# A change to a kernel

A Trainium2 kernel in raw Bass. Each change is traced through the code before it is run; then its result is given, and at the end why.

## The inputs

From the reference program:

~~~python
kernel_name = 'mk_recurrent_d2_jaxref_r8_93f330'
~~~

The reference program's inputs, by name, type and shape:

~~~text
L0_attn_x: float32 [32, 256, 128]
L0_attn_ln1_g: float32 [2, 128]
L0_attn_ln1_b: float32 [2, 128]
L0_attn_ln2_g: float32 [2, 128]
L0_attn_ln2_b: float32 [2, 128]
L0_attn_wq: float32 [2, 128, 128]
L0_attn_bq: float32 [2, 128]
L0_attn_wk: float32 [2, 128, 128]
L0_attn_bk: float32 [2, 128]
L0_attn_wv: float32 [2, 128, 128]
L0_attn_bv: float32 [2, 128]
L0_attn_wo: float32 [2, 128, 128]
L0_attn_w1: float32 [2, 128, 512]
L0_attn_b1: float32 [2, 512]
L0_attn_w2: float32 [2, 512, 128]
L0_ffn_router_w: float32 [64, 128]
L0_ffn_w_gate: float32 [64, 128, 96]
L0_ffn_w_up: float32 [64, 128, 96]
L0_ffn_w_down: float32 [64, 96, 128]
L0_ffn_ws_gate_up: float32 [128, 192]
L0_ffn_ws_down: float32 [96, 128]
L1_attn_Wq: float32 [128, 128]
L1_attn_bq: float32 [128]
L1_attn_Wk: float32 [2, 128, 128]
L1_attn_bk: float32 [2, 128]
L1_attn_Wv: float32 [2, 128, 128]
L1_attn_bv: float32 [2, 128]
L1_attn_Wo: float32 [128, 128]
L1_attn_bo: float32 [128]
L1_attn_ln_g: float32 [128]
L1_attn_ln_b: float32 [128]
L1_ffn_gate_w: float32 [128, 32]
L1_ffn_shared_gate_w: float32 [128, 256]
L1_ffn_shared_up_w: float32 [128, 256]
L1_ffn_shared_down_w: float32 [256, 128]
L1_ffn_routed_gate_w: float32 [32, 128, 256]
L1_ffn_routed_up_w: float32 [32, 128, 256]
L1_ffn_routed_down_w: float32 [32, 256, 128]
~~~

## The kernel

This version passes the check below. Parts that the changes do not touch are left out, as marked.

~~~python
from contextlib import ExitStack
import concourse.bass as bass
from concourse import mybir
F32 = mybir.dt.float32
BF16 = mybir.dt.bfloat16
I32 = mybir.dt.int32
U32 = mybir.dt.uint32
ALU = mybir.AluOpType
ACT = mybir.ActivationFunctionType
X_AXIS = mybir.AxisListType.X
P = 128
C = 128
B = 32
S = 256
TOK = B * S
NT = TOK // P
TPU = S // P
HALF = B // 2
HT = NT // 2
DEPTH = 2
HEADS = 2
# ... lines 22 to 24 left out
E1, F1 = 32, 256
LH, LD = 16, 8
NP = 5 * C
XW = C + E0
EPT = E0 // HALF
SORTED_TILES = NT + E1
IN_FLIGHT = 4
PER_LOAD = 2
EPS = 1e-5
GELU = 1.702
NEG = -1e30
# ... lines 36 to 54 stand in the diff
            return ctx.enter_context(nc.sbuf_tensor(name, shape, dt))
        def sem(name):
            return ctx.enter_context(nc.semaphore(name))
        def sems(stage, names):
            return {n: sem(f"{stage}_{n}") for n in names}
        ps = ctx.enter_context(nc.psum_tensor("ps", [P, 8, 512], F32))
# ... lines 61 to 63 left out
        X = sb("X", [P, NT, C])
# ... lines 65 to 67 left out
        W0 = sb("W0", [P, DEPTH, 1536])
# ... lines 69 to 87 left out
        ROW = sb("ROW", [P, DEPTH * C + NP + C])
        ROT = sb("ROT", [P, 2 * S])
        CST = sb("CST", [P, NCST])
# ... lines 91 to 93 left out
        WS = sb("WS", [P, E0 + 2 * F0])
        WSD = sb("WSD", [F0, C])
        W1 = sb("W1", [P, 1568])
        MHALF = sb("MHALF", [P, 4])
        MHALF4 = sb("MHALF4", [P, 4 * TPU])
# ... lines 99 to 101 left out
        PHALF = sb("PHALF", [P, 1])
# ... lines 103 to 113 left out
        mv = sb("mv", [P, 2, TPU, 2])
        ve = sb("ve", [P, 2, TPU])
        rs = sb("rs", [P, 2, TPU])
# ... lines 117 to 130 left out
        with nc.Block() as block:
            @block.sync
            def _(sp):
                for g in range(2):
                    sp.dma_start(xin[:, g, :, :], x_t[:, HT * g:HT * g + TPU, :]).then_inc(in_sem[g], 16)
                sp.dma_start(COL[:, :], cols).then_inc(ld_first, 16)
                for dst, src in ((WS, ws), (ROT, rot), (ROW, rows), (WSD, wsd)):
                    sp.dma_start(dst[:, :], src).then_inc(ld_w, 16)
                sp.dma_start(W1[:, :], w1).then_inc(ld_late, 16)
            @block.scalar
            def _(act):
                act.dma_start(CST[:, 0:C_BLK], cst[:, 0:C_BLK]).then_inc(ld_first, 16)
                act.dma_start(W0[:, 0, :], w0[:, 0:1536]).then_inc(ld_w, 16)
                act.dma_start(CST[:, C_BLK:], cst[:, C_BLK:]).then_inc(ld_w, 16)
                act.dma_start(W0[:, 1, :], w0[:, 1536:3072]).then_inc(ld_late, 16)
            @block.gpsimd
            def _(pool):
                pool.memset(zero[:, :], 0.0)
                pool.memset(MHALF[:, 0:2], -0.5)
                pool.memset(MHALF[:, 2:4], EPS)
                pool.memset(MHALF4[:, :], -0.5)
                pool.memset(EPS4[:, :], EPS)
                pool.memset(PHALF[:, :], 0.5)
        LAYER = ["stats1", "z1", "zT1", "xl1", "qkv", "qk_sb", "scores", "mx", "probs", "pT", "pT_sb",
                 "pv", "attT", "wo", "stats2", "z2", "zT2", "xl2", "hid", "hT", "y", "xout"]
        layer_sems = sems("layer", LAYER)
        def by_tile(ap):
            return ap.rearrange("p (t c) -> p t c", t=TPU)
        pb = [ps[:, n, :] for n in range(8)]
# ... lines 160 to 177 left out
        def body_tensor(pe, s, i, l, att, ffn, x):
# ... lines 179 to 206 left out
            def scores(g):
                pe.wait_ge(s["qk_sb"], n + g + 1)
                if ffn:
                    pe.wait_ge(s["hT"], FC * (n - 2 + g) + FC)
                for t in range(TPU):
                    for h in range(HEADS):
                        d = slice(h * DH, (h + 1) * DH)
                        last = pe.matmul(pb[2 * g + h][:, t * S:(t + 1) * S], qk[d, g, 0, t * P:(t + 1) * P],
                                         qk[d, g, 1, :], start=True, stop=True)
                last.then_inc(s["scores"], 1)
            def prob_transposes(g):
                for h in range(HEADS):
                    pe.wait_ge(s["probs"], HEADS * (n + g) + h + 1)
# ... lines 220 to 223 left out
                    last.then_inc(s["pT"], 1)
            def attention(g):
                pe.wait_ge(s["pT_sb"], HEADS * (n + g) + HEADS)
                for k in range(TPU):
                    for h in range(HEADS):
                        d = slice(h * DH, (h + 1) * DH)
                        last = pe.matmul(pb[2 * g][d, 0:S], v[:, g, k, d], pT[:, g, h, k, :],
                                         start=(k == 0), stop=(k == TPU - 1))
                last.then_inc(s["pv"], 1)
            def project(g):
                pe.wait_ge(s["attT"], n + g + 1)
                for t in range(TPU):
                    for h in range(HEADS):
                        d = slice(h * DH, (h + 1) * DH)
                        last = pe.matmul(pb[2 * g + h][:, (1 - h) * S + t * C:(1 - h) * S + (t + 1) * C],
                                         attT[d, g, t * P:(t + 1) * P], wo[d, :], start=True, stop=True)
                last.then_inc(s["wo"], 1)
# ... lines 241 to 284 left out
        def z1_affine(act, s, i, l):
            for g in range(2):
                act.wait_ge(s["zT1"], pair(i, l) + g + 1)
                act.activation(zT1[:, g, :], pb[7 - l][:, g * S:(g + 1) * S], ACT.Identity, bias=col(l, B1),
                               scale=col(l, G1)).then_inc(s["xl1"], 1)
        def body_scalar(act, s, i, l, att, ffn, x):
# ... lines 291 to 296 left out
            def affine2(g):
                act.wait_ge(s["zT2"], n - 2 + g + 1)
                act.activation(zT2[:, g, :], pb[6][:, g * S:(g + 1) * S], ACT.Identity, bias=col(l, B2),
                               scale=col(l, G2)).then_inc(s["xl2"], 1)
            def probs(g):
                act.wait_ge(s["mx"], n + g + 1)
                for h in range(HEADS):
                    for t in range(TPU):
                        last = act.activation(pr[:, g, h, t, :], pb[2 * g + h][:, t * S:(t + 1) * S], ACT.Exp,
                                              bias=nmx[:, g, h * TPU + t:h * TPU + t + 1],
# ... lines 307 to 432 left out
        lg = early([P, 2, TPU, E0])
# ... lines 434 to 454 left out
        part = early([E0, CAP, 4])
# ... lines 456 to 783 left out
        carrier = sb("carrier", [P, EPT + 1])
# ... lines 785 to 789 left out
        def stage2():
# ... lines 791 to 797 left out
            with nc.Block() as block:
# ... lines 799 to 828 left out
                def _(pool):
# ... lines 830 to 871 left out
                    pool.tensor_scalar(W0[:, 1, 1024:1536], W0[:, 1, 1024:1536], 1.0 / GELU, None, ALU.mult)\
                        .then_inc(scaled, 1)
# ... lines 874 to 882 left out
                def _(pe):
                    class x:
# ... lines 885 to 889 left out
                        def rows(pe, i):
# ... lines 891 to 898 left out
                        def middle(pe, i, part):
                            if part == 0:
                                x.rows(pe, i)
                                return
                            pe.wait_ge(s["xeT"], i + 1)
                            pe.wait_ge(wg_in, 16 * (i + 1))
                            for j in range(EP):
                                for h in range(2):
                                    half = slice(h * CAP, (h + 1) * CAP)
                                    last = pe.matmul(pb[6][half, j * 2 * F0:(j + 1) * 2 * F0], xeT[:, j, half],
                                                     wg[:, 2 * j + h, :], start=True, stop=True)
                            last.then_inc(s["eg"], 1)
# ... lines 911 to 915 left out
                        def late(pe, i):
                            pe.wait_ge(s["ehT"], i + 1)
                            pe.wait_ge(wd_in, 16 * (i + 1))
                            for j in range(EP):
                                for h in range(2):
                                    half = slice(h * CAP, (h + 1) * CAP)
                                    last = pe.matmul(pb[7][half, j * C:(j + 1) * C], heT[:, j, half],
                                                     wdn[:, 2 * j + h, :], start=True, stop=True)
                            last.then_inc(s["ey"], 1)
                        def front(pe, i):
                            if isinstance(i, int) and i == HALF:
                                return
                            for g in range(2):
                                pe.wait_ge(s["z1"], base + 2 * i + g + 1)
# ... lines 930 to 939 left out
                    pe.wait_ge(scaled, 1)
                    bodies(pe, lambda i, att=True, ffn=True, front=True: body_tensor(pe, s, i, 1, att, ffn, x))
                @block.scalar
                def _(act):
# ... lines 944 to 974 left out
                def _(dve):
# ... lines 976 to 1018 left out
        TE = sb("TE", [1, SORTED_TILES // IN_FLIGHT + 1, 2 * IN_FLIGHT], I32)
        PT = 2 * TPU
        W_WO, W_GATE, W_SG, W_SU, W_SD = 640, 768, 800, 1056, 1312
        def stage3():
# ... lines 1023 to 1029 stand in the diff
            we1_in = sem("mx_we1")
            rb = [late([P, 2, TPU * ROWW]).rearrange("p g (t c) -> p g t c", t=TPU),
                  sb("rb", [P, 2, TPU * ROWW])[:, :, :].rearrange("p g (t c) -> p g t c", t=TPU)]
            n2, rn = late([P, 2, NG]), late([P, 2, NG])
            st, mv = (late([P, 2, TPU * n]).rearrange("p g (t n) -> p g t n", t=TPU) for n in (6, 2))
            ve, nm, rs, nr = (late([P, 2, TPU]) for _ in range(4))
            stA, mvA = late([P, PT, 6]), late([P, PT, 2])
            veA, nmA, rsA, nrA, th, sc, sl, eid = (late([P, PT]) for _ in range(8))
            tef = late([P, 1])
            ca = [late([P, E1]) for _ in range(2)]
            end = [late([P, E1]) for _ in range(2)]
            end_of, new, dg, base, pages = (late([P, E1]) for _ in range(5))
# ... lines 1042 to 1048 stand in the diff
            oh = sb("mx_oh", [P, 2, PT, E1], BF16)
            ix = [sb(f"ix{m}", [P, PT], I32) for m in range(2)]
            carrier = sb("carrier1", [P, 4])
            qkp = [sb(f"qkp{g}", [P, TPU, 3 * C]) for g in range(2)]
# ... lines 1053 to 1058 left out
            n_w = E1 * 768 // HALF
            at = [E1 * 768 - 4 * PT * C]
            xi, gv = ([carve(big[:, :], at, [P, PT, C]) for _ in range(2)] for _ in range(2))
            qT = qk[:, :, 0, :]
            stt_ = [qk[:, g, 1, 0:C] for g in range(2)]
# ... lines 1064 to 1070 stand in the diff
            half, other = slice(0, S), slice(S, 2 * S)
            logit_bank = pb[7][:, S:S + PT * E1].rearrange("p (t e) -> p t e", t=PT)
            rank_bank = pb[6][:, S:S + PT * E1].rearrange("p (t e) -> p t e", t=PT)
            count_bank = pb[6][:, S + PT * E1:S + PT * E1 + E1]
            x1_flat = X[:, :, :].rearrange("p t c -> p (t c)")
            def pair_tiles(i):
                return bass.ds(PT * i, PT)
            class Step:
# ... lines 1079 to 1088 left out
                def placed_ahead(self, lag):
                    return not self.known or self.ahead[lag] > 0
# ... lines 1091 to 1098 left out
            with nc.Block() as block:
                @block.sync
                def _(sp):
                    def load(j, m):
                        sp.dma_start(xi[m], x_t[:, pair_tiles(j), :]).then_inc(ld[m], 16)
                        sp.dma_start(gv[m], ffn0_t[:, pair_tiles(j), :]).then_inc(ld[m], 16)
                    def rows(k):
                        m = k.m
                        if k.placed_ahead(0):
                            for g in range(2):
                                sp.wait_ge(placed[m][g], 16 * TPU * k.ahead[0])
                        sp.dma_start(rb[m][:, :, :, R_X1:R_S1].rearrange("p g t c -> p (g t) c"),
                                     X[:, pair_tiles(k.i), :]).then_inc(row_in[m], 16)
# ... lines 1112 to 1125 left out
                    for m in range(2):
                        sp.wait_ge(row_in[m], 8 * HALF)
                        for g in range(2):
                            sp.wait_ge(placed[m][g], 8 * TPU * HALF)
                @block.gpsimd
                def _(pool):
                    pool.memset(carrier[:, :], 0.0)
# ... lines 1133 to 1163 stand in the diff
                            for g in range(2):
                                pool.wait_ge(placed[m][g], 16 * TPU * k.ahead[-1])
                        pool.tensor_copy(rb[m][:, :, :, R_KEY].rearrange("p g t -> p (g t)"),
                                         CST[:, bass.ds(C_TOKV + PT * (k.i - 1), PT)])
                    def place(k, g):
                        p, m, r = k.i - 2, k.m, k.ahead[-2]
                        pool.wait_ge(s["idx"], p + 1)
                        pool.wait_ge(row_in[m], 16 * (r + 1))
                        pool.wait_ge(s["xs"], p + 1)
                        pool.wait_ge(s["sh"], 2 * p + g + 1)
                        pool.wait_ge(s["s1"], 2 + 2 * p + g + 1)
                        pool.tensor_tensor(carrier[:, g:g + 1], carrier[:, 2:3], carrier[:, 3:4], ALU.add)
                        for t in range(TPU):
                            pool.indirect_dma_start(out=srt[:, :],
                                                    out_offset=bass.IndirectOffsetOnAxis(
                                                        ap=ix[m][:, TPU * g + t:TPU * g + t + 1], axis=0),
                                                    in_=rb[m][:, g, t, :], in_offset=None,
# ... lines 1181 to 1195 stand in the diff
                            rstd_rows(k.i + 2)
                    steps(pool, step)
                @block.tensor
                def _(pe):
                    def project(i, m, g, b):
# ... lines 1201 to 1211 stand in the diff
                        last.then_inc(s["gu"], 1)
# ... lines 1213 to 1220 left out
                    def queries(p, g, b):
                        for t in range(TPU):
                            last = pe.transpose(pb[b][:, t * P:(t + 1) * P], qkp[g][:, t, 0:C], ident)
                        last.then_inc(s["qTp"], 1)
                    def rows(j, m, g, b):
# ... lines 1226 to 1236 left out
                    def ranks(i, m):
                        pe.wait_ge(s["oh"], i + 1)
# ... lines 1239 to 1258 left out
                    def turn(p, g, b):
# ... lines 1260 to 1266 left out
                    def step(k):
# ... lines 1268 to 1286 left out
                        if k.begin:
                            pe.wait_ge(s["lg"], i + 1)
# ... lines 1289 to 1303 left out
                        if k.begin:
                            if k.cont:
                                pe.wait_ge(s["hmul"], 2 * p + 2)
                            else:
                                pe.wait_ge(s["vb"], 1)
# ... lines 1309 to 1316 left out
                        if k.cont:
                            turn(p, 0, 7)
                            if k.begin:
                                pe.wait_ge(s["vb"], 2 * i + 2)
# ... lines 1321 to 1328 left out
                        if k.end and not k.cont:
                            pe.wait_ge(s["tef"], 1)
                            pe.matmul(pb[0][0:1, 0:P], tef[:, :], ident, start=True, stop=True).then_inc(s["table"], 1)
                    steps(pe, step)
# ... lines 1333 to 1340 stand in the diff
                                       bias=PHALF[:, 0:1]).then_inc(s["sq"], 1)
# ... lines 1342 to 1344 left out
                    def gate(p, g):
                        act.wait_ge(s["gu"], 2 * p + g + 1)
                        act.activation(hid[g], pb[2 * g], ACT.Silu).then_inc(s["sgate"], 1)
                    def queries(k, g, b):
                        if k.turn:
                            act.wait_ge(s["xTp"], 2 * (k.i + 1) + g + 1)
                        act.wait_ge(s["qTp"], 2 * (k.i - 1) + g + 1)
# ... lines 1352 to 1355 left out
                    def row_room(k, lag, m, g):
                        if k.placed_ahead(lag):
                            act.wait_ge(placed[m][g], 16 * TPU * k.ahead[lag])
# ... lines 1359 to 1363 left out
                    def norm(p, g):
                        act.wait_ge(s["rstd"], 2 * p + g + 1)
                        for t in range(TPU):
                            last = act.activation(z2[:, g, t, :], pb[4 + g][:, S + t * C:S + (t + 1) * C], ACT.Identity,
                                                  bias=nr[:, g, t:t + 1], scale=rs[:, g, t:t + 1])
                        last.then_inc(s["z2"], 1)
                    def affine(p, g, b):
                        act.wait_ge(s["zTp"], 2 * p + g + 1)
                        act.activation(zT[:, g, :], pb[b][:, half], ACT.Identity, bias=lb, scale=ls).then_inc(s["zT"], 1)
                    def gate_rows(k, lag):
                        m = k.m
                        act.wait_ge(ld[m], 32 * (k.ahead[lag] + 1))
                        act.activation(gv[m], gv[m], ACT.Silu).then_inc(s["gsil"], 1)
                    def norm_rows(j, m):
                        act.drain()
                        act.wait_ge(s["rstdA"], j + 1)
                        for t in range(PT):
                            last = act.activation(zA[m][:, t, :], x1_flat[:, bass.ds(C * (PT * j + t), C)], ACT.Identity,
                                                  bias=nrA[:, t:t + 1], scale=rsA[:, t:t + 1])
# ... lines 1383 to 1392 stand in the diff
                            last = act.activation(rb[m][:, t // TPU, t % TPU, 0:C], zA[m][:, t, :], ACT.Identity,
                                                  scale=sc[:, t:t + 1])
                        last.then_inc(s["xs"], 1)
                    def step(k):
                        i, m, p = k.i, k.m, k.i - 1
                        if k.end:
                            norm(p - 1, 1)
                        if k.cont:
                            shared(k, 0, 6)
                        if k.end:
# ... lines 1403 to 1416 stand in the diff
                        if k.cont:
                            queries(k, 1, 7)
# ... lines 1419 to 1425 stand in the diff
                            rooted(i, 1)
                        if k.cont:
# ... lines 1428 to 1434 stand in the diff
                            gate(i, 0)
                            roots(i)
                    act.activation(carrier_a[:, 1:2], PHALF[:, 0:1], ACT.Copy).then_inc(s["z2"], 2)
                    steps(act, step)
                @block.vector
                def _(dve):
                    ones = CST[:, C_ONE:C_ONE + E1]
                    def of_all(row):
                        return row.unsqueeze(1).to_broadcast([P, PT, E1])
# ... lines 1444 to 1451 stand in the diff
                        dve.wait_ge(s["sq"], 2 * i + g + 1)
# ... lines 1453 to 1476 left out
                    def result(k, g, b):
                        m, p = k.m, k.i - 2
                        if k.placed_ahead(-2):
                            dve.wait_ge(placed[m][g], 16 * TPU * k.ahead[-2])
                        dve.wait_ge(s["wo"], 2 * p + g + 1)
                        dve.tensor_tensor(rb[m][:, g, :, R_S1:R_SH], by_tile(pb[b][:, half]), b_o, ALU.add)\
# ... lines 1483 to 1489 stand in the diff
                    def stats_rows(j):
                        dve.wait_ge(s["x1"], j + 1)
                        if not isinstance(j, int) or j:
                            dve.wait_ge(s["rstdA"], j)
                        for t in range(PT):
                            dve.bn_stats(stA[:, t, :], x1_flat[:, bass.ds(C * (PT * j + t), C)])
                    def moments_rows(j):
                        for t in range(PT):
                            last = dve.bn_aggr(mvA[:, t, :], stA[:, t, :])
                        last.then_inc(s["statsA"], 1)
                    def scores(k):
                        i = k.i
# ... lines 1502 to 1522 stand in the diff
                    def pages_of(m):
                        dve.tensor_scalar(ci[m][:, :], ci[m][:, :], P.bit_length() - 1, None, ALU.logical_shift_right)
                    def needed(m):
                        dve.tensor_tensor(need[:, :], ci[m][:, :], ci[1 - m][:, :], ALU.subtract)
# ... lines 1527 to 1556 stand in the diff
                        rows = ci[0][0:1, 0:E1].rearrange("p (j k) -> p j k", k=IN_FLIGHT)
                        by_chunk = pb[0][0:1, 0:SORTED_TILES].rearrange("p (n j k) -> p n j k", k=IN_FLIGHT, n=SORTED_TILES // E1)
                        for n in range(SORTED_TILES // E1):
                            dve.drain()
                            dve.tensor_copy(rows, by_chunk[:, n, :, :])
# ... lines 1562 to 1567 left out
                    def step(k):
                        i, m, p = k.i, k.m, k.i - 1
                        q = 1 - m
                        if k.begin:
                            scores(k)
                        if k.end:
                            result(k, 0, 7)
# ... lines 1575 to 1592 stand in the diff
                            inverse(1)
                            given(q)
                        if k.begin:
# ... lines 1596 to 1599 left out
                        if k.cont:
                            normed(1)
                            fresh(p, q)
                        if k.end:
# ... lines 1604 to 1611 stand in the diff
                            dve.wait_ge(s["proj"], 2 * i + 1)
                            values(i, 0, 6)
                        if k.cont:
                            state_keys(p, 0)
                            dve.drain()
# ... lines 1617 to 1624 stand in the diff
                            dve.drain()
# ... lines 1626 to 1629 left out
                            moments(p, 0)
# ... lines 1631 to 1641 stand in the diff
                            ranked(m)
                            bias(i, 1)
                        if k.cont:
# ... lines 1645 to 1651 stand in the diff
                            stats_rows(i + 2)
# ... lines 1653 to 1660 stand in the diff
                        if k.end and not k.cont:
                            table_rows()
                    for b in (ca[1], end[1], base[:, :], pages[:, :], ci[1][:, :]):
# ... lines 1664 to 1669 left out
        def stage4():
            n_t = IN_FLIGHT
            chunks = SORTED_TILES // n_t
            s = sems("s4", ["xTp", "xT", "gu", "silu", "h", "hTp", "hT", "yp", "sum", "silu2", "done", "go"])
# ... lines 1674 to 1676 left out
            xt = [carve(room, at, [P, n_t, C]) for _ in range(2)]
# ... lines 1678 to 1691 left out
            def part(b, at):
                return tail[b][:, :, at - C:at]
            with nc.Block() as block:
                @block.sync
                def _(sp):
                    def load(j, b):
                        sp.dma_start(xt[b], srt_t[:, bass.ds(n_t * j, n_t), 0:C]).then_inc(row_in[b], 16)
                    def load_tail(j, b):
                        sp.dma_start(tail[b], srt_t[:, bass.ds(n_t * j, n_t), C:ROWW]).then_inc(end_in[b], 16)
                    def both(q, first=False, last=False):
                        for b in range(2):
                            j = 2 * q + b
                            if not last:
                                sp.wait_ge(s["xTp"], n_t * j + n_t)
                                load(j + 2, b)
                            if not first:
                                sp.wait_ge(s["done"], j - 1)
                                load_tail(j, b)
                    for b in range(2):
                        load(b, b)
                    for b in range(2):
                        load_tail(b, b)
                    both(0, first=True)
                    with sp.Fori(1, chunks // 2 - 1) as q:
                        both(q)
                    both(chunks // 2 - 1, last=True)
                    for b in range(2):
                        sp.wait_ge(put[b], 8 * n_t * chunks)
                @block.tensor
                def _(pe):
# ... lines 1722 to 1778 left out
                def _(act):
                    def rows(t, k):
                        act.wait_ge(s["xTp"], t + 1)
                        act.activation(xT[k % n_t], xTp(k), ACT.Copy).then_inc(s["xT"], 1)
                    def result(j, b):
                        act.wait_ge(s["sum"], j + 1)
                        act.activation(un[b], un[b], ACT.Silu).then_inc(s["silu2"], 1)
                    def chunk(q, b, first=False, final=False):
                        for k in range(n_t):
                            t = n_t * (2 * q + b) + k
                            act.wait_ge(s["gu"], t + 1)
                            act.activation(hb[k], gu(k)[:, 0:F1], ACT.Silu).then_inc(s["silu"], 1)
                            if not (final and k >= 2):
                                rows(t + 2, k + 2)
                            if k == 0 and (not isinstance(q, int) or 2 * q + b >= 2):
                                result(2 * q + b - 2, b)
                    def pair(q, first=False, final=False):
                        for b in range(2):
                            chunk(q, b, first and b == 0, final and b == 1)
                    for t in range(2):
                        rows(t, t)
                    pair(0, first=True)
                    with act.Fori(1, chunks // 2 - 1) as q:
                        pair(q)
                    pair(chunks // 2 - 1, final=True)
                    for b in range(2):
                        result(chunks - 2 + b, b)
# ... lines 1806 to 1813 left out
                    def summed(q, b, j):
                        dve.wait_ge(end_in[b], 16 * (q + 1))
                        dve.wait_ge(s["yp"], n_t * j + n_t)
                        dve.tensor_tensor(un[b], yp(b).rearrange("p (t c) -> p t c", t=n_t), part(b, R_SH), ALU.add)\
                           .then_inc(s["sum"], 1)
# ... lines 1819 to 1827 left out
                        dve.tensor_tensor(ob[b], un[b], part(b, R_X1), ALU.add).then_inc(s["done"], 1)
# ... lines 1829 to 1857 left out
                def _(pool):
                    def store(j, b):
                        pool.wait_ge(s["done"], j + 1)
                        pool.tensor_tensor(carrier4[:, b:b + 1], carrier4[:, 2:3], carrier4[:, 3:4], ALU.add)\
                            .then_inc(s["go"], 1)
                        for k in range(n_t):
                            pool.indirect_dma_start(out=out[:, :],
                                                    out_offset=bass.IndirectOffsetOnAxis(ap=io[b][:, k:k + 1], axis=0),
                                                    in_=ob[b][:, k, :], in_offset=None, bounds_check=TOK - 1,
                                                    oob_is_err=False).then_inc(put[b], 16)
                    pool.memset(carrier4[:, :], 0.0)
                    pool.drain()
                    with pool.Fori(0, chunks // 2) as q:
                        for b in range(2):
                            store(2 * q + b, b)
# ... lines 1873 to 1875 left out
def pack(inputs):
# ... lines 1877 to 1903 left out
    rk = np.concatenate([head] * HEADS)
    d["rot"] = np.concatenate([rk * DH ** -0.5, rk], axis=1).astype(f)
    k = np.zeros((P, NCST), f)
    p = np.arange(P)
    k[:, C_ID:C_ID + P] = np.eye(P)
    k[:, C_BLK:C_BLK + P] = (p[:, None] // LD == p[None, :] // LD) * (1.0 / S) ** 2
    k[:, C_TRI:C_TRI + P] = p[:, None] < p[None, :]
    k[:, C_IOTA:C_IOTA + E1] = np.arange(E1)
# ... lines 1912 to 1918 stand in the diff
    d["ws"] = np.concatenate([a["L0_ffn_router_w"].T, a["L0_ffn_ws_gate_up"]], axis=1)
    d["wsd"] = a["L0_ffn_ws_down"]
    d["we0"] = np.concatenate([a["L0_ffn_w_gate"], a["L0_ffn_w_up"]], axis=2)
    d["wd0"] = a["L0_ffn_w_down"]
    d["w1"] = np.concatenate([a["L1_attn_Wq"].T, a["L1_attn_Wk"][0].T, a["L1_attn_Wk"][1].T, a["L1_attn_Wv"][0].T,
# ... lines 1924 to 1944 left out
~~~

## The check

Each version is built for the chip and then run in the instruction-level simulator with its race detector on. The run must end, and the outputs must be finite and agree with the reference within bounds. A version can fail by a data race, a semaphore race, a deadlock, NaN or inf, wrong values, a read of memory that it has not written, or a refusal by the build. The simulator fills memory that was never written with NaN and refuses most reads of bytes that still belong to an earlier tile. The race detector takes semaphore waits and drains, with what follows from them, as order. Queue order serves between TensorE's matmuls and transposes, except in the row-tile case below; on another engine it does not order a compute instruction's write after an earlier compute instruction's read, whatever the distance. It also counts as data races, when nothing orders them, two engines on one PSUM bank and 32-partition quadrant, reads included; two matmuls from different row tiles of one tiling mode into one bank and quadrant; and two Pool instructions in which different Q7 cores both read or both write the same 16 partitions, the cores being counted from each operand's start partition. A wait on an engine's compute instruction covers its earlier compute instructions. Most reads of SBUF or PSUM bytes last written under another tensor's name are refused, padding included.

## Change 1, to the kernel above

~~~diff
--- before.py
+++ after.py
@@ -36,19 +36,18 @@
 G1, B1, G2, B2, BQ, BK, BH = 0, 1, 2, 3, 4, 5, 6
 NCOL = 6 + FC
 C_ID, C_BLK, C_TRI, C_IOTA, C_TOKV, C_ONE, C_P = 0, 128, 256, 384, 416, 480, 608
-C_TILE = 609
-C_WORD = C_TILE + SORTED_TILES
+C_SEL = 609
+C_WORD = C_SEL + P
 C_SUM = C_WORD + TOK // 16
 NCST = C_SUM + P // 16
 R_KEY, R_X1, R_S1, R_SH, ROWW = C, C + 16, 2 * C + 16, 3 * C + 16, 4 * C + 16
 def mixed_layers(nc, x, w0, cols, rows, rot, cst, ws, wsd, we0, wd0, w1, we1, out):
     xw = nc.dram_tensor("xw", (TOK, XW), F32, kind="Internal").ap()
     ffn0 = nc.dram_tensor("ffn0", (TOK + CAP, C), F32, kind="Internal").ap()
-    rowd = nc.dram_tensor("rowd", (TOK, R_S1), F32, kind="Internal").ap()
     srt = nc.dram_tensor("srt", (SORTED_TILES * P, ROWW), F32, kind="Internal").ap()
     def tiled(d):
         return d.rearrange("(t p) c -> p t c", p=P)
-    x_t, xw_t, ffn0_t, row_t, srt_t = (tiled(d) for d in (x, xw, ffn0[0:TOK, :], rowd, srt))
+    x_t, xw_t, ffn0_t, srt_t = (tiled(d) for d in (x, xw, ffn0[0:TOK, :], srt))
     ctx = ExitStack()
     with ctx:
         def sb(name, shape, dt=F32):
@@ -1023,7 +1022,7 @@
             s = sems("mx", ["proj", "qkb", "vb", "sq", "n2", "nrm", "kn", "gu", "sgate", "hmul", "down",
                             "sh", "states", "state", "qTp", "qT", "lin", "stats", "rstd", "z2", "zTp", "zT", "wo", "s1",
                             "tef", "table", "idx", "gsil", "x1", "statsA", "rstdA", "zA", "xTp", "xT", "logits", "lg",
-                            "top", "oh", "tanh", "sc", "xs"])
+                            "top", "oh", "xs", "xm", "pw", "pwA"])
             ld = [sem(f"mx_ld{m}") for m in range(2)]
             row_in = [sem(f"mx_row_in{m}") for m in range(2)]
             placed = [[sem(f"mx_placed{m}{g}") for g in range(2)] for m in range(2)]
@@ -1042,7 +1041,7 @@
             need = sb("mx_need", [P, E1])
             cnt = sb("mx_cnt", [P, HALF])
             ci = [sb(f"mx_ci{m}", [P, E1], I32) for m in range(2)]
-            lgs, rk = (WS[:, n * PT * E1:(n + 1) * PT * E1].rearrange("p (t e) -> p t e", t=PT) for n in range(2))
+            lr = [WS[:, n * PT * E1:(n + 1) * PT * E1].rearrange("p (t e) -> p t e", t=PT) for n in range(2)]
             far = late([P, PT, E1])
             m8 = sb("mx_m8", [P, PT, 8])
             i8 = sb("mx_i8", [P, PT, 8], U32)
@@ -1064,7 +1063,7 @@
             st0 = [qk[:, g, 1, C:2 * C] for g in range(2)]
             z2 = v
             ls, lb = (COL[:, DEPTH * NCOL + n:DEPTH * NCOL + n + 1] for n in range(2))
-            b_qk = ROW[:, DEPTH * C:DEPTH * C + 3 * C].unsqueeze(1).to_broadcast([P, TPU, 3 * C])
+            b_qk = ROW[:, DEPTH * C:DEPTH * C + 3 * C]
             b_v0, b_v1, b_o = (ROW[:, DEPTH * C + n * C:DEPTH * C + (n + 1) * C].unsqueeze(1).to_broadcast([P, TPU, C])
                                for n in (3, 4, 5))
             pb = [ps[:, n, :] for n in range(8)]
@@ -1133,31 +1132,27 @@
                     for m in range(2):
                         pool.memset(rb[m][:, :, :, R_KEY:R_X1], 0.0)
                     pool.drain()
-                    def power(a, b, c, d, mean_var, done):
+                    def power(a, b, c, d, mean_var, part, n, done):
                         pool.tensor_tensor(a, mean_var[:, :, 1], EPS4[:, 0:a.shape[1]], ALU.add)
-                        pool.tensor_scalar(b, mean_var[:, :, 0], -1.0, None, ALU.mult)
-                        pool.drain()
-                        pool.tensor_tensor(c, a, MHALF4[:, 0:a.shape[1]], ALU.pow)
-                        pool.drain()
+                        pool.tensor_scalar(b, mean_var[:, :, 0], -1.0, None, ALU.mult).then_inc(part, 1)
+                        pool.wait_ge(part, 2 * n + 1)
+                        pool.tensor_tensor(c, a, MHALF4[:, 0:a.shape[1]], ALU.pow).then_inc(part, 1)
+                        pool.wait_ge(part, 2 * n + 2)
                         pool.tensor_tensor(d, b, c, ALU.mult).then_inc(done, 1)
                     def rstd(p, g):
                         pool.wait_ge(s["stats"], 2 * p + g + 1)
-                        power(ve[:, g, :], nm[:, g, :], rs[:, g, :], nr[:, g, :], mv[:, g, :, :], s["rstd"])
+                        power(ve[:, g, :], nm[:, g, :], rs[:, g, :], nr[:, g, :], mv[:, g, :, :], s["pw"], 2 * p + g, s["rstd"])
                     def rstd_rows(j):
                         pool.wait_ge(s["statsA"], j + 1)
                         if not isinstance(j, int) or j:
                             pool.wait_ge(s["zA"], j)
-                        power(veA, nmA, rsA, nrA, mvA, s["rstdA"])
+                        power(veA, nmA, rsA, nrA, mvA, s["pwA"], j, s["rstdA"])
                     def residual(j, m):
                         pool.wait_ge(s["gsil"], j + 1)
-                        pool.tensor_tensor(gv[m], gv[m], X[:, pair_tiles(j), :], ALU.mult)
-                        pool.drain()
+                        pool.tensor_tensor(gv[m], gv[m], X[:, pair_tiles(j), :], ALU.mult).then_inc(s["xm"], 1)
+                        pool.wait_ge(s["xm"], j + 1)
+                        pool.tensor_tensor(carrier[:, 0:1], carrier[:, 2:3], carrier[:, 3:4], ALU.add)
                         pool.tensor_tensor(X[:, pair_tiles(j), :], gv[m], xi[m], ALU.add).then_inc(s["x1"], 1)
-                    def weight(i):
-                        pool.wait_ge(s["tanh"], i + 1)
-                        pool.tensor_tensor(sc, th, PHALF[:, 0:1].to_broadcast([P, PT]), ALU.mult)
-                        pool.drain()
-                        pool.tensor_scalar(sc, sc, 0.5, None, ALU.add).then_inc(s["sc"], 1)
                     def key(k):
                         m = 1 - k.m
                         if k.placed_ahead(-1):
@@ -1181,15 +1176,15 @@
                                                     bounds_check=SORTED_TILES * P - 1).then_inc(placed[m][g], 16)
                     def step(k):
                         if k.end:
-                            for g in range(2):
-                                place(k, g)
+                            place(k, 0)
                         if k.rows and k.begin:
                             residual(k.i + 2, k.m)
                         if k.cont:
                             key(k)
+                        if k.end:
+                            place(k, 1)
+                        if k.cont:
                             rstd(k.i - 1, 0)
-                        if k.begin:
-                            weight(k.i)
                         if k.cont:
                             rstd(k.i - 1, 1)
                         if k.rows:
@@ -1201,11 +1196,12 @@
                         pe.wait_ge(s["xT"], 2 * i + g + 1)
                         for t in range(TPU):
                             xt = xT[m][:, g, t * P:(t + 1) * P]
-                            pe.matmul(pb[2 * g + t], xt, W1[:, 0:4 * C], start=True, stop=True)
+                            pe.matmul(pb[2 * g + t], xt, W1[:, 0:4 * C], start=True, stop=False)
+                            pe.matmul(pb[2 * g + t][:, 0:3 * C], CST[:, C_SEL:C_SEL + P], b_qk, start=False, stop=True)
                             last = pe.matmul(pb[b][:, t * C:(t + 1) * C], xt, W1[:, 4 * C:5 * C], start=True, stop=True)
                         last.then_inc(s["proj"], 1)
                     def hidden(p, m, g):
-                        pe.wait_ge(s["vb"], 2 * p + g + 1)
+                        pe.wait_ge(s["qkb"], 2 * p + g + 1)
                         for n in range(2 * TPU):
                             last = pe.matmul(pb[2 * g + n // 2][:, n % 2 * S:(n % 2 + 1) * S],
                                              W1[:, W_SG + n * P:W_SG + (n + 1) * P], xT[m][:, g, :], start=True, stop=True)
@@ -1333,8 +1329,8 @@
                 @block.scalar
                 def _(act):
                     def rooted(i, g):
-                        act.wait_ge(s["qkb"], 2 * i + g + 1)
-                        act.activation(qkp[g][:, :, :], qkp[g][:, :, :], ACT.Silu)
+                        act.wait_ge(s["vb"], 2 * i + g + 1)
+                        act.activation(qkp[g][:, :, :], ps[:, 2 * g:2 * g + 2, 0:3 * C], ACT.Silu).then_inc(s["qkb"], 1)
                     def squared(g):
                         act.drain()
                         act.activation(sqb[g], qkp[g][:, :, :].rearrange("p t c -> p (t c)"), ACT.Square,
@@ -1383,10 +1379,11 @@
                         last.then_inc(s["zA"], 1)
                     def score(i):
                         act.wait_ge(s["top"], i + 1)
-                        act.activation(th, m8[:, :, 0], ACT.Tanh, scale=0.5).then_inc(s["tanh"], 1)
+                        act.activation(th, m8[:, :, 0], ACT.Tanh, scale=0.5)
+                    def weight():
+                        act.activation(sc, th, ACT.Identity, bias=PHALF[:, 0:1], scale=0.5)
                     def scaled(k):
                         m = k.m
-                        act.wait_ge(s["sc"], k.i + 1)
                         for g in range(2):
                             row_room(k, 0, m, g)
                         for t in range(PT):
@@ -1403,14 +1400,20 @@
                             affine(p - 1, 1, 7)
                         if k.cont:
                             gate(p, 1)
+                        if k.begin:
+                            score(i)
+                        if k.rows:
+                            gate_rows(k, 2)
                         if k.turn:
                             norm_rows(i + 1, 1 - m)
+                        if k.begin:
+                            if not k.turn:
+                                act.drain()
+                            weight()
                         if k.cont:
                             queries(k, 0, 7)
                         if k.turn:
                             turned(i + 1, 1 - m, 0, 7)
-                        if k.rows:
-                            gate_rows(k, 2)
                         if k.begin:
                             rooted(i, 0)
                             squared(0)
@@ -1419,7 +1422,7 @@
                         if k.turn:
                             turned(i + 1, 1 - m, 1, 7)
                         if k.begin:
-                            score(i)
+                            scaled(k)
                         if k.cont:
                             norm(p, 0)
                         if k.begin:
@@ -1428,7 +1431,6 @@
                             affine(p, 0, 7)
                         if k.begin:
                             squared(1)
-                            scaled(k)
                         if k.cont:
                             shared(k, 1, 6)
                         if k.begin:
@@ -1444,8 +1446,6 @@
                     def values(i, g, b):
                         dve.tensor_tensor(vv[g][:, :, C:2 * C], by_tile(pb[b][:, half]), b_v1, ALU.add)
                     def bias(i, g):
-                        dve.tensor_tensor(qkp[g][:, :, :], ps[:, 2 * g:2 * g + 2, 0:3 * C], b_qk, ALU.add)\
-                           .then_inc(s["qkb"], 1)
                         dve.tensor_tensor(vv[g][:, :, 0:C], ps[:, 2 * g:2 * g + 2, 3 * C:4 * C], b_v0, ALU.add)\
                            .then_inc(s["vb"], 1)
                     def squares(i, g):
@@ -1483,7 +1483,7 @@
                            .then_inc(s["s1"], 1)
                     def residual(j, m):
                         dve.wait_ge(s["gsil"], j + 1)
-                        dve.tensor_tensor(gv[m], gv[m], X[:, pair_tiles(j), :], ALU.mult)
+                        dve.tensor_tensor(gv[m], gv[m], X[:, pair_tiles(j), :], ALU.mult).then_inc(s["xm"], 1)
                         dve.drain()
                         dve.tensor_tensor(X[:, pair_tiles(j), :], gv[m], xi[m], ALU.add).then_inc(s["x1"], 1)
                         dve.drain()
@@ -1502,21 +1502,21 @@
                         if k.end:
                             dve.wait_ge(s["wo"], 2 * (i - 2) + 1)
                         dve.wait_ge(s["logits"], i + 1)
-                        dve.tensor_copy(lgs, logit_bank).then_inc(s["lg"], 1)
-                    def best(i):
+                        dve.tensor_copy(lr[k.m], logit_bank).then_inc(s["lg"], 1)
+                    def best(i, m):
                         for t in range(PT):
-                            last = dve.max(out=m8[:, t, :], in_=lgs[:, t, :])
+                            last = dve.max(out=m8[:, t, :], in_=lr[m][:, t, :])
                         last.then_inc(s["top"], 1)
-                    def which():
+                    def which(m):
                         for t in range(PT):
-                            dve.max_index(out=i8[:, t, :], in_max=m8[:, t, :], in_values=lgs[:, t, :])
+                            dve.max_index(out=i8[:, t, :], in_max=m8[:, t, :], in_values=lr[m][:, t, :])
                     def number():
                         dve.tensor_copy(eid, i8[:, :, 0])
                     def hot(m):
                         dve.tensor_tensor(oh[:, m, :, :], eid.unsqueeze(2).to_broadcast([P, PT, E1]),
                                           of_all(CST[:, C_IOTA:C_IOTA + E1]), ALU.is_equal).then_inc(s["oh"], 1)
                     def ranked(m):
-                        dve.tensor_tensor(rk, rank_bank, of_all(base[:, :]), ALU.add)
+                        dve.tensor_tensor(lr[m], rank_bank, of_all(base[:, :]), ALU.add)
                         dve.tensor_tensor(ca[m], count_bank, ca[1 - m], ALU.add)
                     def pages_up(m):
                         dve.tensor_scalar(ci[m][:, :], ca[m], float(P - 1), None, ALU.add)
@@ -1527,30 +1527,29 @@
                         dve.tensor_tensor(end_of[:, :], ci[1 - m][:, :], pages[:, :], ALU.add)
                     def given(m):
                         dve.tensor_tensor_scan(end[m], need[:, :], ones, end[1 - m][:, E1 - 1:E1], ALU.add, ALU.mult)
-                        dve.scalar_tensor_tensor(far[:, :, :], of_all(end_of[:, :]), float(P), rk, ALU.mult, ALU.is_le)
+                        dve.tensor_tensor(new[:, :], ci[m][:, :], pages[:, :], ALU.add)
+                        dve.scalar_tensor_tensor(far[:, :, :], of_all(end_of[:, :]), float(P), lr[m], ALU.mult, ALU.is_le)
                     def fresh(p, m):
-                        dve.tensor_tensor(new[:, :], end[m], ci[m][:, :], ALU.subtract)
+                        dve.tensor_tensor(new[:, :], end[m], new[:, :], ALU.subtract)
                         dve.scalar_tensor_tensor(dg[:, :], end[m], CST[:, C_P:C_P + 1], ones,
                                                  ALU.is_le, ALU.mult, accum_out=cnt[:, bass.ds(p, 1)])
-                    def further():
-                        dve.tensor_tensor(new[:, :], new[:, :], pages[:, :], ALU.subtract)
                     def moved():
                         dve.scalar_tensor_tensor(dg[:, :], need[:, :], 0.0, new[:, :], ALU.is_gt, ALU.mult)
                     def pushed():
                         dve.scalar_tensor_tensor(far[:, :, :], of_all(dg[:, :]), float(P), far[:, :, :], ALU.mult, ALU.mult)
                         dve.tensor_tensor(pages[:, :], pages[:, :], dg[:, :], ALU.add)
                     def added(m):
-                        dve.tensor_tensor(rk, rk, far[:, :, :], ALU.add)
+                        dve.tensor_tensor(lr[m], lr[m], far[:, :, :], ALU.add)
                         dve.scalar_tensor_tensor(base[:, :], pages[:, :], float(P), ca[m], ALU.mult, ALU.add)
                     def picked(m):
-                        dve.tensor_tensor(far[:, :, :], rk, oh[:, m, :, :], ALU.mult)
+                        dve.tensor_tensor(far[:, :, :], lr[m], oh[:, m, :, :], ALU.mult)
                     def summed():
                         dve.tensor_reduce(sl, far[:, :, :], X_AXIS, ALU.add)
                     def slots(k):
-                        m = 1 - k.m
-                        if k.placed_ahead(-1):
+                        m = k.m
+                        if k.placed_ahead(-2):
                             for g in range(2):
-                                dve.wait_ge(placed[m][g], 16 * TPU * k.ahead[-1])
+                                dve.wait_ge(placed[m][g], 16 * TPU * k.ahead[-2])
                         dve.tensor_copy(ix[m][:, :], sl).then_inc(s["idx"], 1)
                     def table_rows():
                         dve.wait_ge(s["table"], 1)
@@ -1575,18 +1574,20 @@
                         if k.cont:
                             pages_up(q)
                         dve.drain()
+                        if k.end:
+                            slots(k)
                         if k.cont:
                             dve.wait_ge(s["nrm"], p + 1)
                             dve.tensor_scalar(n2[:, :, :], n2[:, :, :], 1e-6, None, ALU.add)
                             pages_of(q)
                         if k.begin:
-                            best(i)
+                            best(i, m)
                         dve.drain()
                         if k.cont:
                             inverse(0)
                             needed(q)
                         if k.begin:
-                            which()
+                            which(m)
                         dve.drain()
                         if k.cont:
                             normed(0)
@@ -1604,8 +1605,6 @@
                             result(k, 1, 7)
                         if k.cont:
                             gated(p, 1)
-                            dve.drain()
-                            further()
                         if k.begin:
                             if k.cont:
                                 dve.wait_ge(s["states"], 2 * p + 1)
@@ -1617,8 +1616,6 @@
                             state(p, 0)
                             moved()
                         if k.begin:
-                            if k.cont:
-                                dve.wait_ge(s["qTp"], 2 * p + 1)
                             bias(i, 0)
                         if k.cont:
                             state_keys(p, 1)
@@ -1631,11 +1628,7 @@
                             added(q)
                         if k.begin:
                             squares(i, 0)
-                        if k.cont:
-                            dve.drain()
-                            picked(q)
-                            dve.drain()
-                            summed()
+                        dve.drain()
                         if k.begin:
                             dve.wait_ge(s["proj"], 2 * i + 2)
                             values(i, 1, 6)
@@ -1645,7 +1638,7 @@
                             stats(p, 1)
                             dve.drain()
                             moments(p, 1)
-                            slots(k)
+                            picked(q)
                         if k.rows and not k.begin:
                             residual(i + 2, m)
                         if k.rows:
@@ -1653,8 +1646,11 @@
                         if k.begin:
                             squares(i, 1)
                             gated(i, 0)
+                        if k.rows or k.cont:
+                            dve.drain()
+                        if k.cont:
+                            summed()
                         if k.rows:
-                            dve.drain()
                             moments_rows(i + 2)
                         if k.cont and not k.begin:
                             dve.tensor_reduce(tef[:, :], cnt[:, :], X_AXIS, ALU.add).then_inc(s["tef"], 1)
@@ -1912,7 +1908,7 @@
     k[:, C_TOKV:C_TOKV + NT] = TOK - P * np.arange(NT)[None, :] - p[:, None]
     k[:, C_ONE:C_ONE + P] = 1.0
     k[:, C_P] = p
-    k[:, C_TILE:C_WORD] = np.arange(SORTED_TILES)
+    k[0, C_SEL:C_WORD] = 1.0
     k[:, C_WORD:C_SUM] = 65536.0 * np.arange(TOK // 16)[::-1]
     k[:, C_SUM:] = (p[:, None] // 16 == np.arange(P // 16)) * 2.0 ** (15 - p[:, None] % 16)
     d["cst"] = k
~~~

### Trace

1. The hunks in order.
 - Constants: `C_TILE` becomes `C_SEL` (P columns); `rowd` and `row_t` are removed.
 - Semaphores: `tanh` and `sc` go, `xm`, `pw`, `pwA` come.
 - `lgs`, `rk` become `lr[0..1]`, the same two WS slices. `b_qk` becomes a plain [P, 3C] slice of ROW.
 - Pool: `power` and `residual` wait on semaphores instead of drains; `weight` is removed; `place(k, 1)` moves after `key`.
 - PE: a bias matmul joins `project`; `hidden` waits on `qkb`.
 - ACT: `rooted` reads PSUM banks 2g, 2g+1 and increments `qkb`; `weight` is new; `score`, `gate_rows`, `scaled` move earlier.
 - DVE: `bias` keeps only V0; `lr` is indexed by m; `further` is folded into `given`/`fresh`; `slots` moves one step later; drains move.
 - pack: row 0 of `C_SEL` is ones.

2. Constants. SORTED_TILES = 64 + 32 = 96, so the block grows from 96 to 128 columns and CST by 128 bytes per partition. `C_SEL:C_WORD` is 609:737, width 128. It lies in `CST[:, C_BLK:]`, loaded under `ld_w`. No printed line still names `C_TILE`, `rowd` or `row_t`.

3. Bias matmul. `pe.matmul(pb[2 * g + t], xt, W1[:, 0:4 * C], start=True, stop=False)` sets bits on all 512 columns; the next, `start=False`, covers 0:384. lhsT is one only on contraction row 0, so each output row gains ROW's row 0, which serves as the bias if ROW repeats it over partitions, as its former elementwise use implies. Both matmuls use K = 128, so one row tile. Do columns 384:512, which the matmul with `stop=True` does not write, come out wrong? The Trainium skill's PSUM page says `last_mm` has no observable effect and that a flagless write adds where the bit is set. The values hold.

4. Banks 2g, 2g+1. DVE `bias` reads V0 and increments `vb`; ACT waits `vb` 2i+g+1, then reads Q/K. The two readers are thus ordered. PE `hidden` waits `qkb` 2p+g+1, which follows both. A printed PE wait remains on `vb` 1 and 2i+2; what it guards is partly left out. `values(i, g, 6)` precedes `bias` in DVE, so bank 6 is still covered; reuse of banks 0 to 3 by `hidden` carries its own wait.

5. qkp write moved to ACT, and `dve.wait_ge(s["qTp"], 2 * p + 1)` removed. ACT runs `queries(k, 0, 7)`, which waits `qTp` 2(i-1)+1, before `rooted(i, 0)`, and `queries(k, 1, 7)` before `rooted(i, 1)`. DVE's older reads of qkp precede `bias`, hence `vb`. `squared` begins with a drain.

6. Pool `power`. First trip n = 0: the second op gives part 1, wait 1, pow gives 2, wait 2. Next n = 1: waits 3, 4. Last rstd n = 2·HALF-1 = 31: 63, 64. Only Pool increments these. Is the last multiply's read of `nm` and `rs` ordered before the next write? For `rstd`, stats of p follow DVE `result` of p-1, which waits `wo`, which follows `norm` and so `rstd`. For rows, `zA` >= j follows `rstdA`. Ordered.

7. `xm` is shared: DVE increments for j = 0, 1, Pool from j = 2. Pool at j = 2 waits 3. Could Pool's increment race DVE's second? Pool first waits `gsil` 3, from `gate_rows(k, 2)` at i = 0. The new ACT order puts `score(0)` ahead of that, waiting `top` 1, which DVE issues after `residual(1)`. A wait on DVE's instruction covers its earlier ones, so the count before Pool's increment is 2. The middle trip j = 9 waits 10, all later increments being Pool's own. The carrier write to column 0 has no reader.

8. `key` to the next `place`. The former drains made the R_KEY bytes ready for the DMA. After `key(k)` comes `rstd(k.i - 1, 0)`, also under `k.cont`, whose `pw` wait covers `key`. The GPSIMD page of the Trainium skill warns that consecutive Pool instructions are no barrier; the wait supplies it.

9. ACT weight. `score` writes `th`; the drain is in `norm_rows` when `k.turn`, else the explicit one. `weight` gives 0.5·th + 0.5, as before. `squared(0)` drains before `scaled`, so `sc` is ready. The next step's drain protects `sc` and `th` from overwrite. `m8` is rewritten by `best(i+1)` only after DVE waited on `sq` of step i, which follows `score`.

10. Is there a cycle through the earlier `scaled`? It waits `placed[m]` for i-2, issued by `place(k, 0)` and `place(k, 1)` in this step. These need `idx`, `row_in`, `s1`, `xs`, `sh` of i-2 and, for g = 1, `gsil` (ACT, earlier) and the `placed` counts that `key` waits for. DVE issues `slots` and `result(k, 1, 7)` before `bias(i, 0)`, and ACT has passed `rooted(i, 0)`, which waits on that `bias`. `score` needs `top`; DVE reaches `best` after `nrm` from ACT's previous step, `wo` from ACT's opening and logits. PE's order is partly left out; the printed lines close no cycle.

11. `hidden` waiting on `qkb` adds ACT work before it. The old `bias(i, 0)` already awaited `qTp` 2p+1, so that query transpose precedes `hidden(i, 0)`. The place of `rows` for i+1 relative to `hidden` is not printed.

12. DVE routing. At step i scores, best and which use lr[m]; `ranked(m)` overwrites it after a drain. At step i+1, q names the same slice for `given`, `added`, `picked`, while scores write the other. `added` to `picked`: the unconditional drain. `picked` to `summed`: the drain under `k.rows or k.cont`. `stats_rows` to `moments_rows`: the same drain.

13. `new`: `given` stores ci + pages, `fresh` end minus that, equal to the old two-step result since `pushed` changes pages later. The `given`-to-`fresh` boundary already carried `end[m]`, so its ordering serves `new` too. `fresh` to `moved` has the drain after `state_keys(p, 0)`.

14. `slots(k)` under `k.end` handles p = i-2 in ix[k.m], the slot `place` reads, and waits `placed` with ahead[-2]. First at i = 2, idx 1; last at i = HALF+1 = 17, idx 16. `sl` comes from the previous step's `summed`, with a drain just before `slots`.

15. Weighing. The riskiest new access is ACT's PSUM read in `rooted`, closed by `vb` before and `qkb` after it. Remaining doubt lies in PE lines left out and the stop flag on columns 384:512. No printed line yields a fault; the forecast is a pass.

Verdict before the run: it passes the check (chance of passing: 73 in 100).

### Result

The version passed the check.

## Why change 1 passed

A near version failed with a data race:

~~~text
RaceCondition: Single-core race (core 0)
READ(W0) without proper synchronization with prior op WRITE(W0) which is DVE instruction #2076, but this READ is only synchronized with DVE instructions through #2072.
Prior Instruction I-5432 : DVE TensorScalarPtr out=[dt.float32@W0_set+2833:[[3072, 128], [1, 32]]] in=[dt.float32@W0_set+2865:[[3072, 128], [1, 32]], 128, dt.float32@W0_set+2609:[[3072, 128], [1, 32]]] op0=AluOpType.mult reverse0=False op1=AluOpType.add reverse1=False apply_transpose=False is_tensor_scalar_addr=False is_scalar_tensor_tensor=True is_tensor_tensor_scan=False negate_second_output=False 
[cut]
~~~

From that version to this one (the hunks that bear on the fault; 12 others are left out):

~~~diff
--- before.py
+++ after.py
@@ -1632,4 +1629,5 @@
                         if k.begin:
                             squares(i, 0)
+                        dve.drain()
                         if k.begin:
                             dve.wait_ge(s["proj"], 2 * i + 2)
~~~

The easiest break is `base` on DVE. `added(q)` writes it with `dve.scalar_tensor_tensor(base[:, :], pages[:, :], float(P), ca[m], ...)`, and later in the same step `ranked(m)` reads `of_all(base[:, :])`. The change moved `picked` and `summed` away from between them and removed the two drains that stood with them. Only the new unconditional `dve.drain()` after `squares(i, 0)` remains there in the printed lines.

The near version lacks exactly that drain. Its message names a DVE write of 32 columns at 2833, from an input at 2865 times 128 plus one at 2609, with mult then add. That is the form in `added`. The offsets fit `end_of, new, dg, base, pages` laid out one after another: `pages` is 32 past `base`, and `ca[0]` lies seven blocks, 224, before it. The reader is cut off; it is likely DVE's own `ranked(m)`, ordered through #2072 but not #2076.

The deciding rule is the check's: waits and drains give order, and DVE queue order alone does not make this read safe. The VectorE page of the Trainium skill also denies that the automatic flush makes a same-engine read-after-write safe, yet reports that one intervening DVE op removed the stale read. Other DVE work lies between here, so the effect on a chip is unclear (not run).

The trace in hindsight. Step 12 came nearest: it named the unconditional drain, but for "`added` to `picked`", which the drain after `stats(p, 1)` also separates. It never paired the `base` write in `added` with the read in `ranked`, so the deciding risk went unstated.

Step 9 is false in "The next step's drain protects `sc` and `th` from overwrite" for `th`: the next `score` is issued before the drain that step names. The drain opening `squared(0)`, after `weight`, orders `th`.

Step 10 also misplaces "`wo` from ACT's opening": the printed `wo` waits ahead of `best` count to 2(i-2)+1, group 0, whose `norm` and `affine` ACT issues in its previous step; the opening serves group 1.

Steps 3, 10, 11 and 13 lean on left-out lines: ROW's repetition, PE's order, and the `given` to `fresh` boundary. The pass settles the doubts about the stop flag on columns 384:512 and about a cycle, for the simulator.

To carry over. When a change moves a block away together with its drains, list every value written before the old drains and read or overwritten after them on that engine, and every value read before and overwritten after them, not just the moved block's operands; here `base` depended on a drain that had stood for `picked`.
